# Re-chunking the expert FFN's down-projection: hidden axis in 128-row chunks, with the short last chunk folded

A Trainium2 kernel in raw Bass, reviewed for correctness before it was run.

## The reference

~~~python
import numpy as np
import jax
import jax.numpy as jnp
def _softmax(x, axis=-1):
    return jax.nn.softmax(x, axis=axis)
def _gelu(x):
    return jax.nn.gelu(x, approximate=True)
def _silu(x):
    return jax.nn.silu(x)
def _sigmoid(x):
    return jax.nn.sigmoid(x)
def _layernorm(x, axis=-1, eps=1e-05):
    m = jnp.mean(x, axis=axis, keepdims=True)
    v = jnp.var(x, axis=axis, keepdims=True)
    return (x - m) / jnp.sqrt(v + eps)
def _scatter_add(tgt, idx, src, axis=0):
    return tgt.at[idx].add(src)
def _segment_sum(src, seg, n):
    return jax.ops.segment_sum(src, seg, n)
kernel_name = 'mk_gnn_ffn_d1_gnn_r8_70b83b'
def setup_inputs(seed: int=0):
    np.random.seed(seed)
    _w = jnp.asarray
    def _rec_inputs():
        import jax
        import jax.numpy as jnp
        _gk = jax.random.key(seed)
        x = -0.0003713 + 1 * jax.random.normal(jax.random.fold_in(_gk, 1), (6250, 256), jnp.float32)
        _s = jax.random.randint(jax.random.fold_in(_gk, 2), (50000,), 0, 6250, jnp.int32)
        _d = jax.random.randint(jax.random.fold_in(_gk, 3), (50000,), 0, 6250, jnp.int32)
        _loop = jnp.arange(6250, dtype=jnp.int32)
        src = jnp.concatenate([_s, _d, _loop])
        dst = jnp.concatenate([_d, _s, _loop])
        _o = jnp.argsort(dst, stable=True)
        src = src[_o]
        dst = dst[_o]
        return (x, src, dst)
    x, src, dst = _rec_inputs()
    def _L0_gnn_setup():
        import jax, jax.numpy as jnp
        import numpy as np
        N_NODES = 6250
        N_EDGES = 200000
        IN_FEATS = 256
        HIDDEN = 512
        OUT_FEATS = 256
        EPS = 0.0
        key = jax.random.key(seed)
        ks = jax.random.split(key, 6)
        x = jax.random.normal(ks[0], (N_NODES, IN_FEATS), dtype=jnp.float32)
        edge_row = jax.random.randint(ks[1], (N_EDGES,), 0, N_NODES, dtype=jnp.int32)
        edge_col = jax.random.randint(ks[2], (N_EDGES,), 0, N_NODES, dtype=jnp.int32)
        W1 = jax.random.uniform(ks[3], (IN_FEATS, HIDDEN), dtype=jnp.float32, minval=-1.0 / np.sqrt(IN_FEATS), maxval=1.0 / np.sqrt(IN_FEATS))
        b1 = jnp.zeros((HIDDEN,), dtype=jnp.float32)
        W2 = jax.random.uniform(ks[4], (HIDDEN, OUT_FEATS), dtype=jnp.float32, minval=-1.0 / np.sqrt(HIDDEN), maxval=1.0 / np.sqrt(HIDDEN))
        b2 = jnp.zeros((OUT_FEATS,), dtype=jnp.float32)
        return {'x': x, 'edge_row': edge_row, 'edge_col': edge_col, 'W1': W1, 'b1': b1, 'W2': W2, 'b2': b2}
    _L0_gnn_all = _L0_gnn_setup()
    _L0_gnn_in = {k: v for k, v in _L0_gnn_all.items() if k in ('W1', 'b1', 'W2', 'b2')}
    del _L0_gnn_all
    def _L0_ffn_setup():
        import jax, jax.numpy as jnp
        import numpy as np
        N_EXPERTS = 8
        TOP_K = 2
        key = jax.random.key(seed)
        ks = jax.random.split(key, 5)
        B, T, C, E, H = (8, 256, 256, 8, 682)
        scale = 1.0 / np.sqrt(C)
        return {'x': jax.random.normal(ks[0], (B, T, C), dtype=jnp.float32), 'router_w': jax.random.normal(ks[1], (E, C), dtype=jnp.float32) * scale, 'w1': jax.random.normal(ks[2], (E, H, C), dtype=jnp.float32) * scale, 'w2': jax.random.normal(ks[3], (E, C, H), dtype=jnp.float32) * (1.0 / np.sqrt(H)), 'w3': jax.random.normal(ks[4], (E, H, C), dtype=jnp.float32) * scale}
    _L0_ffn_all = _L0_ffn_setup()
    _L0_ffn_in = {k: v for k, v in _L0_ffn_all.items() if k in ('router_w', 'w1', 'w2', 'w3')}
    del _L0_ffn_all
    return {'x': x, 'src': src, 'dst': dst, 'L0_gnn_W1': _L0_gnn_in['W1'], 'L0_gnn_b1': _L0_gnn_in['b1'], 'L0_gnn_W2': _L0_gnn_in['W2'], 'L0_gnn_b2': _L0_gnn_in['b2'], 'L0_ffn_router_w': _L0_ffn_in['router_w'], 'L0_ffn_w1': _L0_ffn_in['w1'], 'L0_ffn_w2': _L0_ffn_in['w2'], 'L0_ffn_w3': _L0_ffn_in['w3']}
def reference(x, src, dst, L0_gnn_W1, L0_gnn_b1, L0_gnn_W2, L0_gnn_b2, L0_ffn_router_w, L0_ffn_w1, L0_ffn_w2, L0_ffn_w3):
    import jax
    import jax.numpy as jnp
    def _L0_gnn_ref(x, edge_row, edge_col, W1, b1, W2, b2):
        import jax, jax.numpy as jnp
        import numpy as np
        N_NODES = 6250
        N_EDGES = 200000
        IN_FEATS = 256
        HIDDEN = 512
        OUT_FEATS = 256
        EPS = 0.0
        agg = jax.ops.segment_sum(x[edge_col], edge_row, num_segments=N_NODES)
        h = agg + (1.0 + EPS) * x
        h = h @ W1 + b1
        out = h @ W2 + b2
        return out
    def _L0_ffn_ref(x, router_w, w1, w2, w3):
        import jax, jax.numpy as jnp
        import numpy as np
        N_EXPERTS = 8
        TOP_K = 2
        B, T, C = x.shape
        flat = x.reshape(-1, C)
        logits = flat @ router_w.T
        probs = jax.nn.softmax(logits, axis=-1)
        topk_probs, topk_idx = jax.lax.top_k(probs, TOP_K)
        topk_probs = topk_probs / (jnp.sum(topk_probs, axis=-1, keepdims=True) + 1e-09)
        onehot = jax.nn.one_hot(topk_idx, N_EXPERTS, dtype=flat.dtype)
        gates = jnp.einsum('nk,nke->ne', topk_probs, onehot)
        h1 = jnp.einsum('nc,ehc->neh', flat, w1)
        h3 = jnp.einsum('nc,ehc->neh', flat, w3)
        h = jax.nn.silu(h1) * h3
        y = jnp.einsum('neh,ech->nec', h, w2)
        out = jnp.einsum('ne,nec->nc', gates, y)
        return out.reshape(B, T, C)
    x = x + _L0_gnn_ref(_layernorm(x, axis=-1), src, dst, L0_gnn_W1, L0_gnn_b1, L0_gnn_W2, L0_gnn_b2)
    x = x + _L0_ffn_ref(_layernorm(x, axis=-1)[None], L0_ffn_router_w, L0_ffn_w1, L0_ffn_w2, L0_ffn_w3)[0]
    return x
_drawn_inputs = setup_inputs
def setup_inputs(seed=0):
    import zlib
    import numpy as np
    out = dict(_drawn_inputs(seed))
    spreads = {'L0_gnn_b1': (0.0, 0.1), 'L0_gnn_b2': (0.0, 0.1)}
    factors = {}
    for name, (base, spread) in spreads.items():
        noise = np.random.default_rng([zlib.crc32(name.encode()), seed]).standard_normal(out[name].shape)
        drawn = base * np.exp(spread * noise) if base else spread * noise
        out[name] = jnp.asarray(drawn.astype(out[name].dtype))
    for name, factor in factors.items():
        out[name] = (out[name] * factor).astype(out[name].dtype)
    return out
~~~

## The kernel before

This version passed the check below.

Parts that the change does not touch are left out, as marked.

~~~python
import concourse.bass as bass
from concourse import mybir
from contextlib import ExitStack
RMAX = bass.bass_isa.ReduceOp.max
P = 128
N, C, H, E = 6250, 256, 682, 8
GH = 512
NT = (N + P - 1) // P
ROWS = NT * P
DUMP = ROWS
ALLR = ROWS + P
EDGES = 106250
GT = 8
PT = 4
EG = (EDGES + P * GT - 1) // (P * GT)
ET = EG * GT
QT = 4
NCOPY = 4
TG = 7
NG = NT // TG
HB = 3
NP = (TG + 1) // 2
FT = (2 * ROWS + E * (P - 1)) // P
MT = FT + 3
DT = 4
TAB = (E - 1) * ROWS + MT * P
HC = 341
KC = 6
KH = 114
W13 = 2 * 4 * HC
W2C = KC * C
W2B = E * W13
WCOLS = W2B + E * W2C
WCH = WCOLS // EG
SY, SX, SW, SH = 64.0, 64.0, 64.0, 4.0
EPS = 1e-5
assert NT == TG * NG and WCH * EG == WCOLS and EG % PT == 0 and (FT - 1) % DT == 0 and NG == 7
def gnn_moe(nc, x, srcT, dstT, src_rows, gw1t, gb1t, gw2, gb2, rwt, wall, out):
    f32, f16, bf16 = mybir.dt.float32, mybir.dt.float16, mybir.dt.bfloat16
    i32, u32 = mybir.dt.int32, mybir.dt.uint32
    ALU, ACT, AX = mybir.AluOpType, mybir.ActivationFunctionType, mybir.AxisListType
    ds = bass.ds
    Offset = bass.IndirectOffsetOnAxis
    dram = lambda name, shape, dt: nc.dram_tensor(name, shape, dt).ap()
    agg = [dram(f"agg{r}", (ALLR, C), f32) for r in range(NCOPY)]
    yhl = dram("yhl", (ALLR, 2 * C), f16)
    xhat_d = dram("xhat_d", (ALLR, C), f32)
    srow_d = dram("srow_d", (2, ET * P), f16)
    table = dram("table", (TAB, 2), i32)
    tiled = lambda t: t.rearrange("(t p) c -> p t c", p=P)
    x_t, out_t, yhl_t, xhat_t = tiled(x), tiled(out), tiled(yhl), tiled(xhat_d)
    agg_t = [tiled(a) for a in agg]
    with ExitStack() as ctx:
        sb = lambda name, shape, dt: ctx.enter_context(nc.sbuf_tensor(name, shape, dt))
        sem = lambda name: ctx.enter_context(nc.semaphore(name))
        WH = sb("WH", [P, WCOLS], f16)
        WL = sb("WL", [P, WCOLS], f16)
        WHf = WH[:, :].bitcast(f32)
        x_all = WHf[:, 0:NT * C].rearrange("p (t c) -> p t c", c=C)
        zeros = WHf[:, NT * C:NT * C + 2560]
        y_all = WL[:, 0:NT * 2 * C].rearrange("p (t c) -> p t c", c=2 * C)
        WLi = WL[:, :].bitcast(i32)
        T0 = NT * C
        tab_init = WLi[:, T0:T0 + 2 * (TAB // P)].rearrange("p (t w) -> p t w", w=2)
        T1 = T0 + 2 * (TAB // P)
        srow_i = WLi[:, T1:T1 + ET]
        srow_s = WLi[:, T1 + ET:T1 + 2 * ET]
        srow_h = WL[:, 2 * (T1 + 2 * ET):2 * (T1 + 2 * ET) + 2 * ET].rearrange("p (w t) -> p w t", w=2)
        assert 2 * (T1 + 2 * ET) + 2 * ET <= WCOLS and NT * C + 2560 <= WCOLS // 2
        iota_i = sb("iota_i", [P, P], i32)
        iota_f = sb("iota_f", [P, P], f32)
        iota_h = sb("iota_h", [P, P], f16)
        pcol_i = sb("pcol_i", [P, 1], i32)
        pcol = sb("pcol", [P, 1], f32)
        ident = sb("ident", [P, P], f32)
        before = sb("before", [P, P], f16)
        ones_h = sb("ones_h", [P, P], f16)
# ... lines 78 to 87 left out
        loc_f = sb("loc_f", [P, ET], f32)
        ext = sb("ext", [P, 2, EG], f32)
        exta = sb("exta", [P, 2, EG], f32)
        far = sb("far", [P, EG], f32)
        keep = sb("keep", [P, 2], f32)
        win_i = sb("win_i", [P, EG], i32)
        wide_f = sb("wide_f", [P, 1], f32)
        wide_i = sb("wide_i", [P, 1], i32)
# ... lines 96 to 101 left out
        ROOM = 11520
        room = sb("room", [P, ROOM], f32)
        cur = [0]
        def take(words, dt, pattern=None, **sizes):
            v = room[:, cur[0]:cur[0] + words]
            cur[0] += words
            assert cur[0] <= ROOM, cur[0]
            if dt != f32:
                v = v.bitcast(dt)
            return v.rearrange(pattern, **sizes) if pattern else v
        ybuf = take(2 * GT * C, f16, "p (s k c) -> p s k c", s=2, k=GT)
        obuf = take(2 * GT * C, f32, "p (s k c) -> p s k c", s=2, k=GT)
        srow = take(GT * P, f16, "p (s n) -> p s n", s=2)
        wstage = take(2 * WCH, f32, "p (s n) -> p s n", s=2)
        mv_a = wstage[:, 0, 0:2 * NT].rearrange("p (t w) -> p t w", w=2)
        rstd_a = wstage[:, 0, 2 * NT:3 * NT]
        eqb = take(QT * P, bf16, "p (q n) -> p q n", q=2)
        oneh = take(GT * P // 2, bf16, "p (k n) -> p k n", k=GT)
        msel = take(QT * P, f16, "p (q n) -> p q n", q=2)
        isdup = take(GT, f32)
        away = take(GT, f32)
        eidx = take(2 * GT, i32, "p (s k) -> p s k", s=2)
        gidx_b = take(1, i32)
        gw_a = room[:, 2 * GT * C:2 * GT * C + 8 * C].rearrange("p (j c) -> p j c", c=C)
        bsplit = obuf[0:1, 1, GT - 2:GT, :].rearrange("p k c -> p (k c)")[:, 0:3 * C // 2].bitcast(bf16)\
            .rearrange("p (n c) -> p n c", n=3)
        cur[0] = 0
        hsum = take(HB * TG * C, f32, "p (s t c) -> p s t c", s=HB, t=TG)
        xres = take(2 * TG * C, f32, "p (s t c) -> p s t c", s=2, t=TG)
        xhat = take(TG * C, f32, "p (t c) -> p t c", t=TG)
        pair = lambda t: t[:, 0:2 * C].rearrange("p (t k n) -> p t k n", t=2, k=2)
        first = [xhat, hsum[:, HB - 1, :, :], xres[:, 1, :, :]]
        xT = [pair(take(2 * C, f32)), pair(src_i[:, :].bitcast(f32))]
        hT = [pair(loc_f), pair(dst_i[:, :].bitcast(f32))]
        cur[0] = 0
        xg = take(2 * C, f32, "p (s c) -> p s c", s=2)
        xTh = take(C, f16, "p (s k n) -> p s k n", s=2, k=2)
        xTl = take(C, f16, "p (s k n) -> p s k n", s=2, k=2)
        sg = take(2 * HC, f32, "p (s n) -> p s n", s=2)
        hb = take(KC * KH, f32)
        hTh = take(KC * P // 2, f16, "p (j n) -> p j n", j=KC)
        hTl = take(KC * P // 2, f16, "p (j n) -> p j n", j=KC)
        yg = take(C, f32)
        slots = take(2 * MT, i32, "p (i w) -> p i w", w=2)
        slotsf = slots.bitcast(f32)
        bst = sb("bst", [P, TG, 6], f32)
        mv = sb("mv", [P, TG, 2], f32)
        rstd = sb("rstd", [P, TG], f32)
        mx = sb("mx", [P, TG, 8], f32)
        mxi = sb("mxi", [P, TG, 8], u32)
        sel = sb("sel", [P, 2, TG], f32)
        dif = sb("dif", [P, TG, 8], f32)
        exs = sb("exs", [P, TG, 8], f32)
        prb = sb("prb", [P, 4, TG], f32)
        oneh_e = sb("oneh_e", [P, 2, TG, E], f32)
        picked = sb("picked", [P, TG, E], f16)
        rank = sb("rank", [P, TG, E], f32)
        prod = sb("prod", [P, 2, TG, E], f32)
        place = sb("place", [P, 2, TG], f32)
        place_i = sb("place_i", [P, 2, 2, TG], i32)
        base = sb("base", [P, E], f32)
        tok = sb("tok", [P, TG], f32)
        load_ = sb("load_", [P, 2, TG, 2, 2], i32)
        loadf = load_[:, :, :, :, :].bitcast(f32)
        cnt = sb("cnt", [P, E], f32)
        cnt_i = sb("cnt_i", [P, E], i32)
        ntl = sb("ntl", [P, E], f32)
# ... lines 169 to 176 left out
        ps = ctx.enter_context(nc.psum_tensor("ps", [P, 8, 512], f32))
# ... lines 178 to 255 left out
        ZW = 2560
        ZD = ALLR // P * C // ZW
        INIT_ALL = 16 * ((NCOPY - 2) * ZD + 4 + 1 + 2 * NG)
        FIRST = [n % (NCOPY - 1) for n in range(2 * GT - 1)] + [NCOPY - 1]
# ... lines 260 to 262 left out
        ADDED = [before_add(r, ET // NCOPY) for r in range(NCOPY)]
# ... lines 264 to 292 left out
        def _(sp):
# ... lines 294 to 328 left out
            def group_loads(g, s):
                win = sp.value_load(part(win_i[0:1, :], g), min_val=0, max_val=N - 1)
                with sp.If(wide == 0):
                    sp.sem_inc(s_win[s], 16 * (GT - 1))
                    sp.dma_start(ybuf[:, s, 0, :], yhl[ds(win, P), :]).then_inc(s_win[s], 16)
                sp.dma_start(wstage[:, s, :], wall[g] if isinstance(g, int)
                             else wall[ds(g, 1), :, :].rearrange("a p n -> p (a n)")).then_inc(s_wst[s], 16)
            for g in range(2):
                group_loads(g, g)
# ... lines 338 to 346 left out
            for r in range(NCOPY):
                sp.wait_ge(s_add[r], ADDED[r])
            sp.wait_ge(s_wl, EG)
            def sum_load(g):
                if g >= HB:
# ... lines 352 to 357 left out
            for g in range(NG):
# ... lines 359 to 366 left out
                sp.dma_start(xres[:, s, :, :], x_t[:, t, :]).then_inc(s_xr[s], 16)
            sp.wait_ge(s_meta, 1)
            for s in range(2):
                sp.wait_ge(s_scat[s], 16 * 2 * TG * ((NG + 1 - s) // 2))
                sp.wait_ge(s_st[s], 16 * ((NG + 1 - s) // 2))
            sp.wait_ge(s_sth, 16 * NG)
            def slot_loads(it):
                for s in range(2):
# ... lines 375 to 379 left out
                    sp.dma_start(slots[:, ds(i, 1), :],
                                 table[ds(row, P), :].rearrange("(a p) w -> p a w", p=P)).then_inc(s_slot[s], 16)
            turns(sp, slot_loads, MT // 2)
            for s in range(2):
                sp.wait_ge(s_slot[s], MT // 2 * 16)
        @block.gpsimd
        def _(pool):
# ... lines 387 to 412 left out
            def edge_groups(it):
                for u in range(PT):
                    s, g, pairs = u % 2, it * PT + u, it * (PT // 2) + u // 2
                    with pool.If(wide == 1):
                        if later(g * 4):
                            pool.wait_ge(s_ob, g * 4)
                        for k in range(GT):
                            if later((pairs * GT + k) * 16):
                                pool.wait_ge(s_win[s], (pairs * GT + k) * 16)
                            pool.tensor_copy(gidx_b, dst_i[:, ds(g * GT + k, 1)]).then_inc(s_wcp, 1)
                            pool.wait_ge(s_wcp, g * GT + k + 1)
                            apart(pool)
# ... lines 425 to 474 left out
            def fetch(i, s, seen, done, copies):
# ... lines 476 to 479 left out
                pool.tensor_copy(gidx[:, s:s + 1], slots[:, i, 0:1] if isinstance(i, int)
                                 else slots[:, ds(i, 1), 0]).then_inc(s_cp, 1)
                pool.wait_ge(s_cp, copies)
                apart(pool)
                pool.indirect_dma_start(xg[:, s, :], None, xhat_d[:, :],
                                        Offset(ap=gidx[:, s:s + 1], axis=0)).then_inc(s_xg[s], 16)
            def add_out(i, copies):
# ... lines 487 to 489 left out
                pool.tensor_copy(sidx[:, :], slots[:, i, 0:1] if isinstance(i, int)
                                 else slots[:, ds(i, 1), 0]).then_inc(s_cp, 1)
                pool.wait_ge(s_cp, copies)
                pool.wait_ge(d_y, i + 1)
# ... lines 494 to 509 left out
            add_out(FT - 1, 2 * FT + 2)
            pool.wait_ge(s_acc, 16 * FT)
            pool.wait_ge(s_xg[0], 16 * (FT // 2 + 2))
            pool.wait_ge(s_xg[1], 16 * (FT // 2 + 1))
        @block.tensor
        def _(pe):
# ... lines 516 to 521 left out
            for j in range(4):
                mm(ps[0:1, 2, 0:C], b1col[:, j:j + 1], gw_a[:, 4 + j, :], start=j == 0, stop=False)
            mm(ps[0:1, 2, 0:C], ones_r[0:1, 0:1], b2row[:, :], start=False, stop=True).then_inc(s_w12, 1)
            pe.wait_ge(s_w12c, 1)
            pe.wait_ge(s_edges, 1)
            wide = pe.value_load(wide_i[0:1, 0:1], min_val=0, max_val=1)
            def edge_groups(it):
                for s in range(2):
# ... lines 530 to 533 left out
                    for q in range(2):
                        mm(ps[:, q, :], mix[:, :], srow[0:2, s, q * QT * P:(q + 1) * QT * P],
                           start=True, stop=True).then_inc(s_bc, 1)
                    pe.wait_ge(s_one, g + 1)
                    if later(g):
# ... lines 539 to 567 left out
            turned_to = [0]
            def gnn_out(g, pairs, ahead=True):
                def turn_sums(j):
                    n = g * NP + j
# ... lines 572 to 599 left out
            def router(g):
                if g:
                    pe.wait_ge(s_mx, g)
                def turn_x(j):
# ... lines 604 to 606 left out
                    for i, t in enumerate(pair_of(j)):
                        pe.wait_ge(s_xn, g * TG + t + 1)
                        for k in range(2):
                            last = nc.tensor.transpose(ps[:, n % 2, (2 * i + k) * P:(2 * i + k + 1) * P],
                                                       xhat[:, t, k * P:(k + 1) * P], ident[:, :])
                    last.then_inc(s_xt, 1)
                turn_x(0)
                for j in range(NP):
# ... lines 615 to 618 left out
                    for i, t in enumerate(pair_of(j)):
                        for k in range(2):
                            last = mm(ps[:, 6, t * E:(t + 1) * E], xT[n % 2][:, i, k, :], rw_sb[:, k, :],
                                      start=k == 0, stop=k == 1)
                    last.then_inc(s_lg, 1)
            def ranks(g):
# ... lines 625 to 627 left out
                flat = picked[:, :, :].rearrange("p t e -> p (t e)")
                mm(ps[:, 7, 0:TG * E], before[:, :], flat, start=True, stop=False, skip_group_check=True)
                for d in range(1, TG):
                    mm(ps[:, 7, d * E:TG * E], ones_h[:, :], flat[:, 0:(TG - d) * E], start=False,
                       stop=d == TG - 1, skip_group_check=True)
                for t in range(TG):
                    last = mm(ps[:, 7, 64:64 + E], ones_h[:, :], picked[:, t, :], start=t == 0, stop=t == TG - 1)
                last.then_inc(s_rk, 1)
            pe.wait_ge(s_bias3, 16)
            gnn_out(0, (0, NP))
            gnn_out(1, (0, 2), False)
            router(0)
            gnn_out(1, (2, 3))
# ... lines 641 to 648 left out
                if g + 2 < NG:
                    gnn_out(g + 2, (1, NP))
                if g + 1 < NG:
                    router(g + 1)
            def turn_tile(i, s, seen):
                pe.wait_ge(s_xg[s], seen)
                if later(i):
                    pe.wait_ge(d_x, i)
                for k in range(2):
                    last = nc.tensor.transpose(ps[:, 6, k * P:(k + 1) * P], xg[:, s, k * P:(k + 1) * P], ident[:, :])
                last.then_inc(p_x, 1)
            def hidden(i, s, halves, col, first):
                for c in halves:
                    if not first:
                        pe.wait_ge(d_h, i * 2 - 1 + c)
                    for k, (xp, wp) in enumerate(((xTh, WH), (xTh, WL), (xTl, WH))):
                        for kk in range(2):
                            for m in range(2):
                                o = kk * 4 * HC + c * 2 * HC + m * HC
                                last = mm(ps[:, 2 * c + m, 0:HC], xp[:, s, kk, :], wp[:, ds(col + o, HC)],
                                          start=k == 0 and kk == 0, stop=k == 2 and kk == 1)
                    last.then_inc(p_h, 1)
            def turn_h(i):
                pe.wait_ge(d_h, i * 2 + 2)
                if later(i * 2):
                    pe.wait_ge(d_t, i * 2)
                for j in range(KC):
                    last = nc.tensor.transpose(ps[0:KH, 4 + j // 3, (j % 3) * P:(j % 3 + 1) * P],
                                               hb[:, j * KH:(j + 1) * KH], ident[:, :])
                    if j % 3 == 2:
                        last.then_inc(p_t, 1)
            def output(i, col):
                pe.wait_ge(d_t, i * 2 + 2)
                if later(i):
                    pe.wait_ge(d_y, i)
                for j in range(KC):
                    for n, (hp, wp) in enumerate(((hTh, WH), (hTh, WL), (hTl, WH))):
                        last = mm(ps[:, 7, 0:C], hp[0:KH, j, :], wp[0:KH, ds(col + j * C, C)],
                                  start=j == 0 and n == 0, stop=j == KC - 1 and n == 2)
                last.then_inc(p_y, 1)
            def column(row, i):
                v = meta[0:1, row, i:i + 1] if isinstance(i, int) else meta[0:1, row, ds(i, 1)]
                return pe.value_load(v, min_val=0 if row == 1 else W2B,
                                     max_val=(E - 1) * W13 if row == 1 else W2B + (E - 1) * W2C)
            pe.wait_ge(s_meta, 1)
            turn_tile(0, 0, 16)
            pe.wait_ge(d_x, 1)
            hidden(0, 0, (0,), column(1, 0), True)
            turn_tile(1, 1, 16)
            hidden(0, 0, (1,), column(1, 0), True)
            def tiles(it):
                for o in range(DT):
                    i = it * DT + 1 + o
                    w13, w2 = column(1, i), column(2, i - 1)
                    turn_h(i - 1)
                    pe.wait_ge(d_x, i + 1)
                    hidden(i, (1 + o) % 2, (0,), w13, False)
                    turn_tile(i + 1, o % 2, (it * (DT // 2) + (2 + o) // 2 + 1) * 16)
                    hidden(i, (1 + o) % 2, (1,), w13, False)
                    output(i - 1, w2)
            turns(pe, tiles, FT // DT)
            turn_h(FT - 1)
            output(FT - 1, column(2, FT - 1))
        @block.scalar
        def _(act):
            copy = lambda o, i, scale=1.0: nc.scalar.activation(o, i, ACT.Copy, scale=scale)
            act.wait_ge(s_w12, 1)
            copy(w12[:, :, :], ps[:, 0:2, 0:C])
            copy(b12[:, :], ps[0:1, 2, 0:C]).then_inc(s_w12c, 1)
            def roots(n, out_, in_):
                act.wait_ge(s_var, n)
                nc.scalar.activation(out_, in_, ACT.Sqrt).then_inc(s_sd, 1)
            roots(1, rstd_a, mv_a[:, :, 1])
            with act.Fori(0, NG) as g:
                act.wait_ge(s_yn, g + 1)
                copy(y_all[:, ds(g * TG, TG), 0:C], x_all[:, ds(g * TG, TG), :], SY).then_inc(s_yh, 1)
            act.wait_ge(s_bias, 1)
            act.dma_start(brows[:, :], bsplit).then_inc(s_bias3, 16)
            act.wait_ge(s_bias3, 16)
            def edge_groups(it):
                for s in range(2):
                    g = it * 2 + s
                    for q in range(2):
                        act.wait_ge(s_sel, g * 2 + q + 1)
                        copy(msel[:, q, :], ps[:, 2 + q, :]).then_inc(s_selc, 1)
                    if later(g):
                        act.wait_ge(s_free, g)
                    for j in range(GT // 2):
                        act.wait_ge(s_o, g * 4 + j + 1)
                        copy(obuf[:, s, 2 * j:2 * j + 2, :], ps[:, 4 + j % 2, :].rearrange("p (k c) -> p k c", k=2),
                             1.0 / SY).then_inc(s_ob, 1)
                    if isinstance(g, int):
                        act.wait_ge(s_init, INIT_ALL)
                    act.wait_ge(s_wst[s], it * 16 + 16)
                    copy(WH[:, ds(g * WCH, WCH)], wstage[:, s, :], SW).then_inc(s_wh, 1)
            turns(act, edge_groups, EG // 2)
            def turned(g, pairs, ready, read, out_, done):
                for j in range(*pairs):
# ... lines 747 to 750 left out
                    w = min(2, TG - 2 * j)
                    copy(out_[n % 2][:, 0:w, :, :], ps[:, n % 2, 0:w * C]
                         .rearrange("p (t k n) -> p t k n", t=w, k=2)).then_inc(done, 1)
            def sums(g, pairs):
# ... lines 755 to 781 left out
            roots(4, rstd[:, :], mv[:, :, 1])
            for g in range(1, NG):
                store_xhat(g)
                if g + 2 < NG:
                    sums(g + 2, (0, 1))
                exponentials(g)
                if g + 2 < NG:
                    sums(g + 2, (1, NP))
                if g + 1 < NG:
                    router_in(g + 1, (0, 2))
                if g + 2 < NG:
                    store_x2(g + 2)
                if g + 1 < NG:
                    router_in(g + 1, (2, NP))
                if g + 2 < NG:
                    roots(g + 4, rstd[:, :], mv[:, :, 1])
            def high_x(i, s):
                act.wait_ge(p_x, i + 1)
                if not isinstance(i, int) or i > 1:
                    act.wait_ge(p_h, i * 2 - 2)
                copy(xTh[:, s, :, :], ps[:, 6, 0:C].rearrange("p (k n) -> p k n", k=2), SX).then_inc(a_x, 1)
            def high_h(i):
                for c in range(2):
                    act.wait_ge(p_t, i * 2 + c + 1)
                    if c == 0:
                        if later(i):
                            act.wait_ge(p_y, i)
                    copy(hTh[0:KH, 3 * c:3 * c + 3, :],
                         ps[0:KH, 4 + c, 0:3 * P].rearrange("p (j n) -> p j n", j=3)).then_inc(a_t, 1)
            def silu(i, c, first=False):
                act.wait_ge(p_h, i * 2 + c + 1)
                if not first:
                    act.wait_ge(d_h, i * 2 - 1 + c)
                nc.scalar.activation(sg[:, c, :], ps[:, 2 * c, 0:HC], ACT.Silu,
                                     scale=1.0 / (SX * SW)).then_inc(a_s, 1)
            high_x(0, 0)
            silu(0, 0, True)
            high_x(1, 1)
            silu(0, 1, True)
            def tiles(it):
                for o in range(DT):
                    i = it * DT + 1 + o
                    high_h(i - 1)
                    silu(i, 0)
                    high_x(i + 1, o % 2)
                    silu(i, 1)
            turns(act, tiles, FT // DT)
            high_h(FT - 1)
        @block.vector
        def _(dve):
            v = nc.vector
            chain = Chain(dve, s_dve)
            cp = v.tensor_copy
            dve.wait_ge(s_zero, 1)
            t0 = tab_init[:, :, 0]
            chain(v.tensor_scalar(t0, t0, P - 1, None, ALU.bitwise_and))
            v.tensor_scalar(t0, t0, DUMP, None, ALU.add).then_inc(s_tab, 1)
            dve.wait_ge(s_in, 48)
            chain(v.tensor_scalar(srow_s, srow_i, 6, None, ALU.logical_shift_right))
            chain(cp(srow_h[:, 0, :], srow_s))
            chain(v.tensor_scalar(srow_s, srow_i, 63, None, ALU.bitwise_and))
            cp(srow_h[:, 1, :], srow_s).then_inc(s_srow, 1)
            chain(cp(loc_f[:, :], dst_i[:, :]))
            grouped = loc_f[:, :].rearrange("p (g k) -> p g k", k=GT)
            v.tensor_reduce(ext[:, 0, :], grouped, AX.X, ALU.max)
            chain(v.tensor_reduce(ext[:, 1, :], grouped, AX.X, ALU.min))
            v.tensor_scalar(ext[:, 1, :], ext[:, 1, :], -1.0, None, ALU.mult).then_inc(s_ext, 1)
            dve.wait_ge(s_const, 1)
            cp(iota_f[:, :], iota_i[:, :])
            cp(iota_h[:, :], iota_i[:, :])
            cp(pcol[:, :], pcol_i[:, :])
            cp(tnum[:, :], tnum_i[:, :])
            chain(v.tensor_scalar(pow_i[:, :], pow_i[:, :], 23, None, ALU.logical_shift_left))
            cp(pow_b[:, :], pow_i[:, :].bitcast(f32))
            v.tensor_scalar(thr[:, :], pow_i[:, :].bitcast(f32), 2.5, None, ALU.mult)
            v.tensor_scalar(dumpcol[:, :], pcol[:, :], float(DUMP), None, ALU.add)
            v.tensor_scalar(base[:, :], iota_f[:, 0:E], float(ROWS), None, ALU.mult)
            v.tensor_scalar(tok[:, :], iota_f[:, 0:TG], float(P), None, ALU.mult)
            chain(cp(src_f[:, :], src_i[:, :]))
            chain(v.tensor_scalar(tok[:, :], tok[:, :], pcol[:, 0:1], None, ALU.add))
            dve.wait_ge(s_ar, 1)
            v.tensor_scalar(win_i[:, :], exta[:, 1, :], -1.0, None, ALU.mult)
            chain(v.tensor_tensor(far[:, :], exta[:, 0, :], exta[:, 1, :], ALU.add))
            chain(v.tensor_reduce(keep[:, 0:1], far[:, :], AX.X, ALU.max))
            chain(v.tensor_scalar(wide_f[:, :], keep[:, 0:1], float(P), None, ALU.is_ge))
            cp(wide_i[:, :], wide_f[:, :])
            v.tensor_tensor(grouped, grouped, exta[:, 1, :].unsqueeze(2).broadcast_to([P, EG, GT]), ALU.add)
            v.tensor_scalar(keep[:, 0:1], wide_f[:, :], -1.0, 1.0, ALU.mult, ALU.add)
            chain(v.tensor_tensor(keep[:, 1:2], wide_f[:, :], pcol[:, :], ALU.mult))
            v.tensor_scalar(loc_f[:, :], loc_f[:, :], keep[:, 0:1], keep[:, 1:2], ALU.mult, ALU.add)\
                .then_inc(s_edges, 1)
            def norms(src, n):
# ... lines 874 to 899 left out
            def low_y(g):
                dve.wait_ge(s_yh, g + 1)
                t = ds(g * TG, TG)
                v.scalar_tensor_tensor(y_all[:, t, C:2 * C], x_all[:, t, :], SY, y_all[:, t, 0:C],
                                       ALU.mult, ALU.subtract).then_inc(s_yl, 1)
            def scale_y(g):
                for t in range(TG):
# ... lines 907 to 920 left out
            def edge_groups(it):
                chain.enter(it, 2 * 3)
                for s in range(2):
# ... lines 924 to 943 left out
                    chain(v.tensor_tensor(away, away, src_f[:, ds(g * GT, GT)], ALU.add))
                    cp(eidx[:, s, :], away).then_inc(s_idx, 1)
                    if isinstance(g, int):
                        dve.wait_ge(s_init, INIT_ALL)
                    dve.wait_ge(s_wh, g + 1)
                    v.scalar_tensor_tensor(WL[:, ds(g * WCH, WCH)], wstage[:, s, :], SW, WH[:, ds(g * WCH, WCH)],
                                           ALU.mult, ALU.subtract).then_inc(s_wl, 1)
            turns(dve, edge_groups, EG // 2)
            chain.leave(EG // 2)
            def over(col):
                return col.unsqueeze(2).broadcast_to([P, TG, E])
            def residual(g):
# ... lines 956 to 968 left out
            def pick(g):
# ... lines 970 to 976 left out
                chain(last)
                v.tensor_tensor(dif[:, :, :], mx[:, :, :], over(mx[:, :, 0]), ALU.subtract).then_inc(s_mx, 1)
                chain(cp(sel[:, :, :], mxi[:, :, 0:2].rearrange("p t k -> p k t")))
                for k in range(2):
# ... lines 981 to 984 left out
            def gates(g):
                dve.wait_ge(s_ex, g + 1)
                chain(v.tensor_reduce(prb[:, 0, :], exs[:, :, :], AX.X, ALU.add))
                chain(v.reciprocal(prb[:, 1, :], prb[:, 0, :]))
                v.tensor_tensor(prb[:, 2, :], exs[:, :, 1], prb[:, 1, :], ALU.mult)
                chain(v.tensor_tensor(prb[:, 1, :], exs[:, :, 0], prb[:, 1, :], ALU.mult))
                chain(v.tensor_tensor(prb[:, 3, :], prb[:, 1, :], prb[:, 2, :], ALU.add))
                chain(v.tensor_scalar(prb[:, 3, :], prb[:, 3, :], 1e-9, None, ALU.add))
# ... lines 993 to 995 left out
                for k in range(2):
                    v.tensor_tensor(loadf[:, g % 2, :, k, 1], prb[:, 1 + k, :], prb[:, 0, :], ALU.mult)
                    last = cp(load_[:, g % 2, :, k, 0], tok[:, :])
                chain(last)
                chain(v.tensor_scalar(tok[:, :], tok[:, :], float(TG * P), None, ALU.add))
            def places(g):
# ... lines 1002 to 1005 left out
                for k in range(2):
                    last = v.tensor_tensor(prod[:, k, :, :], oneh_e[:, k, :, :], rank[:, :, :], ALU.mult)
                chain(last)
                for k in range(2):
                    last = v.tensor_reduce(place[:, k, :], prod[:, k, :, :], AX.X, ALU.add)
                chain(last)
                cp(place_i[:, g % 2, :, :], place[:, :, :]).then_inc(s_pos, 1)
            dve.wait_ge(s_h0[0], 16)
            for r in range(1, NCOPY):
# ... lines 1015 to 1031 left out
                pick(g)
                if g + 1 < NG:
                    normalize(g + 1)
                gates(g)
                places(g)
                if g + 2 < NG:
                    residual(g + 2)
                    statistics(g + 2)
            dve.wait_ge(s_pos, NG)
            chain(v.tensor_scalar(cnt[:, :], iota_f[:, 0:E], -float(ROWS), float(P - 1), ALU.mult, ALU.add))
            chain(v.tensor_tensor(cnt[:, :], cnt[:, :], base[:, :], ALU.add))
            chain(cp(cnt_i[:, :], cnt[:, :]))
            chain(v.tensor_scalar(cnt_i[:, :], cnt_i[:, :], 7, None, ALU.logical_shift_right))
            chain(cp(ntl[:, :], cnt_i[:, :]))
            chain(v.tensor_scalar(jump[:, :], ntl[:, :], -float(P), float(ROWS), ALU.mult, ALU.add))
            chain(cp(tend[:, 0:1], ntl[:, 0:1]))
            for e in range(1, E):
                chain(v.tensor_tensor(tend[:, e:e + 1], tend[:, e - 1:e], ntl[:, e:e + 1], ALU.add))
            chain(v.memset(acc_e[:, :], 0.0))
            chain(v.tensor_scalar(acc_r[:, :], tnum[:, :], float(P), None, ALU.mult))
            for e in range(E - 1):
                chain(v.tensor_scalar(past[:, :], tnum[:, :], tend[:, e:e + 1], None, ALU.is_ge))
                v.tensor_tensor(acc_e[:, :], acc_e[:, :], past[:, :], ALU.add)
                chain(v.scalar_tensor_tensor(acc_r[:, :], past[:, :], jump[:, e:e + 1], acc_r[:, :], ALU.mult, ALU.add))
            cp(meta[:, 0, :], acc_r[:, :])
            v.tensor_scalar(meta[:, 1, :], acc_e[:, :], float(W13), None, ALU.mult)
            chain(v.tensor_scalar(meta[:, 2, :], acc_e[:, :], float(W2C), float(W2B), ALU.mult, ALU.add))
            v.memset(hb[:, H:KC * KH], 0.0).then_inc(s_meta, 1)
            def low_x(i, s):
                dve.wait_ge(a_x, i + 1)
                v.scalar_tensor_tensor(xTl[:, s, :, :], ps[:, 6, 0:C].rearrange("p (k n) -> p k n", k=2), SX,
                                       xTh[:, s, :, :],
                                       ALU.mult, ALU.subtract).then_inc(d_x, 1)
            def low_h(i):
                for c in range(2):
                    dve.wait_ge(a_t, i * 2 + c + 1)
                    if c == 0:
                        if later(i):
                            dve.wait_ge(p_y, i)
                    v.tensor_tensor(hTl[0:KH, 3 * c:3 * c + 3, :],
                                    ps[0:KH, 4 + c, 0:3 * P].rearrange("p (j n) -> p j n", j=3),
                                    hTh[0:KH, 3 * c:3 * c + 3, :], ALU.subtract).then_inc(d_t, 1)
            def gated(i, c):
                dve.wait_ge(a_s, i * 2 + c + 1)
                if later(i * 2):
                    dve.wait_ge(p_t, i * 2)
                v.scalar_tensor_tensor(hb[:, c * HC:(c + 1) * HC], ps[:, 2 * c + 1, 0:HC], SH / (SX * SW),
                                       sg[:, c, :], ALU.mult, ALU.mult).then_inc(d_h, 1)
            def weighed(i, s, turn):
                dve.wait_ge(p_y, i + 1)
                if later(i * 16):
                    dve.wait_ge(s_acc, i * 16)
                dve.wait_ge(s_slot[s], turn * 16 + 16)
                gate = slotsf[:, i, 1:2] if isinstance(i, int) else slotsf[:, ds(i, 1), 1]
                v.tensor_scalar(yg, ps[:, 7, 0:C], gate, 1.0 / (SH * SW), ALU.mult, ALU.mult).then_inc(d_y, 1)
            low_x(0, 0)
            gated(0, 0)
            low_x(1, 1)
            gated(0, 1)
            def tiles(it):
                for o in range(DT):
                    i = it * DT + 1 + o
                    low_h(i - 1)
                    gated(i, 0)
                    low_x(i + 1, o % 2)
                    gated(i, 1)
                    weighed(i - 1, o % 2, it * (DT // 2) + o // 2)
            turns(dve, tiles, FT // DT)
            low_h(FT - 1)
            weighed(FT - 1, (FT - 1) % 2, FT // 2)
def kernel(**inputs):
    import numpy as np
    import concourse.bacc as bacc
    from concourse.bass_utils import run_bass_kernel_spmd
    a = {k: np.asarray(v) for k, v in inputs.items()}
    pad = np.pad
    src = pad(a["src"], (0, ET * P - EDGES), constant_values=DUMP)
    dst = pad(a["dst"], (0, ET * P - EDGES), constant_values=N - 1)
    w1, w3 = (a[n].transpose(0, 2, 1).reshape(E, 2, P, 2, 1, HC) for n in ("L0_ffn_w1", "L0_ffn_w3"))
    w13 = np.concatenate([w1, w3], axis=4).reshape(E * 2, P, 4 * HC).transpose(1, 0, 2).reshape(P, -1)
    w2 = pad(a["L0_ffn_w2"].transpose(0, 2, 1), ((0, 0), (0, KC * KH - H), (0, 0))).reshape(E * KC, KH, C)
    w2 = pad(w2, ((0, 0), (0, P - KH), (0, 0))).transpose(1, 0, 2).reshape(P, -1)
    wall = np.concatenate([w13, w2], axis=1).reshape(P, EG, WCH).transpose(1, 0, 2)
    arrays = {
        "x": pad(a["x"], ((0, ALLR - N), (0, 0))),
        "srcT": src.reshape(ET, P).T, "dstT": dst.reshape(ET, P).T, "src_rows": src.reshape(P, ET),
        "gw1t": a["L0_gnn_W1"].T, "gb1t": a["L0_gnn_b1"].reshape(GH // P, P).T,
        "gw2": a["L0_gnn_W2"], "gb2": a["L0_gnn_b2"].reshape(1, C),
        "rwt": a["L0_ffn_router_w"].T, "wall": wall,
    }
    arrays = {f"{k}_dram": np.ascontiguousarray(v) for k, v in arrays.items()}
    nc = bacc.Bacc("TRN2", target_bir_lowering=False, num_devices=1)
    args = [nc.dram_tensor(k, v.shape, mybir.dt.from_np(v.dtype), kind="ExternalInput").ap()
            for k, v in arrays.items()]
    out = nc.dram_tensor("out_dram", (ALLR, C), mybir.dt.float32, kind="ExternalOutput").ap()
    gnn_moe(nc, *args, out)
    r = run_bass_kernel_spmd(nc, [arrays], core_ids=[0])
    return r.results[0]["out_dram"][0:N]
~~~

## The change

The hidden axis of 682 is split into five full chunks of 128 rows and a tail of 42, in place of six chunks of 114, so that transposes, copies and matmuls use all 128 partitions. The tail's hidden values and its w2 rows are duplicated 64 rows lower. The tail's stationary operand then holds the fp16 high part in rows 0 to 63 and the low part in rows 64 to 127. One matmul against WH thus yields both high·WH and low·WH, and a 64-row matmul adds high·WL, so a tile takes 17 output matmuls where it took 18.

~~~diff
--- before.py
+++ after.py
@@ -24,18 +24,18 @@
 MT = FT + 3
 DT = 4
 TAB = (E - 1) * ROWS + MT * P
 HC = 341
-KC = 6
-KH = 114
+KC = (H + P - 1) // P
+KR = H - (KC - 1) * P
 W13 = 2 * 4 * HC
 W2C = KC * C
 W2B = E * W13
 WCOLS = W2B + E * W2C
 WCH = WCOLS // EG
 SY, SX, SW, SH = 64.0, 64.0, 64.0, 4.0
 EPS = 1e-5
-assert NT == TG * NG and WCH * EG == WCOLS and EG % PT == 0 and (FT - 1) % DT == 0 and NG == 7
+assert NT == TG * NG and WCH * EG == WCOLS and EG % PT == 0 and (FT - 1) % DT == 0 and NG == 7 and KC == 6 and KR <= 64
 def gnn_moe(nc, x, srcT, dstT, src_rows, gw1t, gb1t, gw2, gb2, rwt, wall, out):
     f32, f16, bf16 = mybir.dt.float32, mybir.dt.float16, mybir.dt.bfloat16
     i32, u32 = mybir.dt.int32, mybir.dt.uint32
     ALU, ACT, AX = mybir.AluOpType, mybir.ActivationFunctionType, mybir.AxisListType
@@ -137,9 +137,9 @@
         xg = take(2 * C, f32, "p (s c) -> p s c", s=2)
         xTh = take(C, f16, "p (s k n) -> p s k n", s=2, k=2)
         xTl = take(C, f16, "p (s k n) -> p s k n", s=2, k=2)
         sg = take(2 * HC, f32, "p (s n) -> p s n", s=2)
-        hb = take(KC * KH, f32)
+        hb = take(KC * P, f32)
         hTh = take(KC * P // 2, f16, "p (j n) -> p j n", j=KC)
         hTl = take(KC * P // 2, f16, "p (j n) -> p j n", j=KC)
         yg = take(C, f32)
         slots = take(2 * MT, i32, "p (i w) -> p i w", w=2)
@@ -672,20 +672,22 @@
                 pe.wait_ge(d_h, i * 2 + 2)
                 if later(i * 2):
                     pe.wait_ge(d_t, i * 2)
                 for j in range(KC):
-                    last = nc.tensor.transpose(ps[0:KH, 4 + j // 3, (j % 3) * P:(j % 3 + 1) * P],
-                                               hb[:, j * KH:(j + 1) * KH], ident[:, :])
+                    last = nc.tensor.transpose(ps[:, 4 + j // 3, (j % 3) * P:(j % 3 + 1) * P],
+                                               hb[:, j * P:(j + 1) * P], ident[:, :])
                     if j % 3 == 2:
                         last.then_inc(p_t, 1)
             def output(i, col):
                 pe.wait_ge(d_t, i * 2 + 2)
                 if later(i):
                     pe.wait_ge(d_y, i)
-                for j in range(KC):
+                for j in range(KC - 1):
                     for n, (hp, wp) in enumerate(((hTh, WH), (hTh, WL), (hTl, WH))):
-                        last = mm(ps[:, 7, 0:C], hp[0:KH, j, :], wp[0:KH, ds(col + j * C, C)],
-                                  start=j == 0 and n == 0, stop=j == KC - 1 and n == 2)
+                        mm(ps[:, 7, 0:C], hp[:, j, :], wp[:, ds(col + j * C, C)], start=j == 0 and n == 0, stop=False)
+                j = KC - 1
+                mm(ps[:, 7, 0:C], hTl[:, j, :], WH[:, ds(col + j * C, C)], start=False, stop=False)
+                last = mm(ps[:, 7, 0:C], hTh[0:64, j, :], WL[0:64, ds(col + j * C, C)], start=False, stop=True)
                 last.then_inc(p_y, 1)
             def column(row, i):
                 v = meta[0:1, row, i:i + 1] if isinstance(i, int) else meta[0:1, row, ds(i, 1)]
                 return pe.value_load(v, min_val=0 if row == 1 else W2B,
@@ -805,10 +807,10 @@
                     act.wait_ge(p_t, i * 2 + c + 1)
                     if c == 0:
                         if later(i):
                             act.wait_ge(p_y, i)
-                    copy(hTh[0:KH, 3 * c:3 * c + 3, :],
-                         ps[0:KH, 4 + c, 0:3 * P].rearrange("p (j n) -> p j n", j=3)).then_inc(a_t, 1)
+                    copy(hTh[:, 3 * c:3 * c + 3, :],
+                         ps[:, 4 + c, 0:3 * P].rearrange("p (j n) -> p j n", j=3)).then_inc(a_t, 1)
             def silu(i, c, first=False):
                 act.wait_ge(p_h, i * 2 + c + 1)
                 if not first:
                     act.wait_ge(d_h, i * 2 - 1 + c)
@@ -1055,9 +1057,9 @@
                 chain(v.scalar_tensor_tensor(acc_r[:, :], past[:, :], jump[:, e:e + 1], acc_r[:, :], ALU.mult, ALU.add))
             cp(meta[:, 0, :], acc_r[:, :])
             v.tensor_scalar(meta[:, 1, :], acc_e[:, :], float(W13), None, ALU.mult)
             chain(v.tensor_scalar(meta[:, 2, :], acc_e[:, :], float(W2C), float(W2B), ALU.mult, ALU.add))
-            v.memset(hb[:, H:KC * KH], 0.0).then_inc(s_meta, 1)
+            v.memset(hb[:, H:KC * P], 0.0).then_inc(s_meta, 1)
             def low_x(i, s):
                 dve.wait_ge(a_x, i + 1)
                 v.scalar_tensor_tensor(xTl[:, s, :, :], ps[:, 6, 0:C].rearrange("p (k n) -> p k n", k=2), SX,
                                        xTh[:, s, :, :],
@@ -1067,17 +1069,27 @@
                     dve.wait_ge(a_t, i * 2 + c + 1)
                     if c == 0:
                         if later(i):
                             dve.wait_ge(p_y, i)
-                    v.tensor_tensor(hTl[0:KH, 3 * c:3 * c + 3, :],
-                                    ps[0:KH, 4 + c, 0:3 * P].rearrange("p (j n) -> p j n", j=3),
-                                    hTh[0:KH, 3 * c:3 * c + 3, :], ALU.subtract).then_inc(d_t, 1)
+                    w = 3 - c
+                    last = v.tensor_tensor(hTl[:, 3 * c:3 * c + w, :],
+                                           ps[:, 4 + c, 0:w * P].rearrange("p (j n) -> p j n", j=w),
+                                           hTh[:, 3 * c:3 * c + w, :], ALU.subtract)
+                    if c == 1:
+                        cp(hTl[0:64, KC - 1, :], hTh[0:64, KC - 1, :])
+                        last = v.tensor_tensor(hTl[64:P, KC - 1, :], ps[64:P, 5, 2 * P:3 * P], hTh[64:P, KC - 1, :],
+                                               ALU.subtract)
+                    last.then_inc(d_t, 1)
             def gated(i, c):
                 dve.wait_ge(a_s, i * 2 + c + 1)
                 if later(i * 2):
                     dve.wait_ge(p_t, i * 2)
-                v.scalar_tensor_tensor(hb[:, c * HC:(c + 1) * HC], ps[:, 2 * c + 1, 0:HC], SH / (SX * SW),
-                                       sg[:, c, :], ALU.mult, ALU.mult).then_inc(d_h, 1)
+                last = v.scalar_tensor_tensor(hb[:, c * HC:(c + 1) * HC], ps[:, 2 * c + 1, 0:HC], SH / (SX * SW),
+                                              sg[:, c, :], ALU.mult, ALU.mult)
+                if c == 1:
+                    last = v.scalar_tensor_tensor(hb[:, H - KR + 64:H + 64], ps[:, 3, HC - KR:HC], SH / (SX * SW),
+                                                  sg[:, 1, HC - KR:HC], ALU.mult, ALU.mult)
+                last.then_inc(d_h, 1)
             def weighed(i, s, turn):
                 dve.wait_ge(p_y, i + 1)
                 if later(i * 16):
                     dve.wait_ge(s_acc, i * 16)
@@ -1108,10 +1120,11 @@
     src = pad(a["src"], (0, ET * P - EDGES), constant_values=DUMP)
     dst = pad(a["dst"], (0, ET * P - EDGES), constant_values=N - 1)
     w1, w3 = (a[n].transpose(0, 2, 1).reshape(E, 2, P, 2, 1, HC) for n in ("L0_ffn_w1", "L0_ffn_w3"))
     w13 = np.concatenate([w1, w3], axis=4).reshape(E * 2, P, 4 * HC).transpose(1, 0, 2).reshape(P, -1)
-    w2 = pad(a["L0_ffn_w2"].transpose(0, 2, 1), ((0, 0), (0, KC * KH - H), (0, 0))).reshape(E * KC, KH, C)
-    w2 = pad(w2, ((0, 0), (0, P - KH), (0, 0))).transpose(1, 0, 2).reshape(P, -1)
+    w2 = pad(a["L0_ffn_w2"].transpose(0, 2, 1), ((0, 0), (0, KC * P - H), (0, 0)))
+    w2[:, H - KR + 64:H + 64] = w2[:, H - KR:H]
+    w2 = w2.reshape(E * KC, P, C).transpose(1, 0, 2).reshape(P, -1)
     wall = np.concatenate([w13, w2], axis=1).reshape(P, EG, WCH).transpose(1, 0, 2)
     arrays = {
         "x": pad(a["x"], ((0, ALLR - N), (0, 0))),
         "srcT": src.reshape(ET, P).T, "dstT": dst.reshape(ET, P).T, "src_rows": src.reshape(P, ET),
~~~

## The check

The check is the build for the chip, then a run in the instruction-level simulator with its race detector on. The run must end, and the outputs must be finite and agree with the reference within bounds. The ways it can end:

A. it passes
B. a data race: two accesses to the same memory (SBUF, PSUM or DRAM) that nothing orders, a PSUM bank conflict among them
C. a semaphore race: a wait that different increments can meet, or an increment or clear that is not ordered with a wait and can change what the wait sees
D. deadlock or hang: instructions wait on each other for ever, whether the build finds the cycle, the simulator stops, or the run times out
E. NaN or inf turns up in an output or on the way
F. wrong values: finite, but they differ from the reference by more than the check allows
G. a read of memory that was never written or still holds another tile's data, or an access out of bounds
H. the build refuses the kernel: no space, an operand or instruction that the hardware rules do not allow, or a check of the builder such as low-precision accumulation
I. the chip stops the program with an error

## The review, before the run

**Indices and layout.** KC = 809//128 = 6 and KR = 682 − 640 = 42, so the new assert holds. `hb[:, H - KR + 64:H + 64]` is columns 704:746, which is chunk 5, rows 64 to 105 after the transpose. Its source `ps[:, 3, HC - KR:HC]` is columns 299:341 of the second half, hidden units 640 to 681. The host line `w2[:, H - KR + 64:H + 64] = w2[:, H - KR:H]` slices axis 1 of an (8, 768, 256) array that `np.pad` has just allocated, so it is writable and the two ranges are disjoint. W2C, WCOLS and WCH (328) do not change.

**Arithmetic of the tail.** `hTl[0:64, 5]` receives the high part and `hTl[64:P, 5]` the low part. WH rows 0:42 and 64:106 hold the same weights. The two tail matmuls sum to high·WH + low·WH + high·WL, the same three terms as before. Both copies of h come from the same operands, so the high part subtracted in rows 64 and up matches.

**Uninitialised reads.** Columns 682:704 and 746:768 of `hb` come from `v.memset(hb[:, H:KC * P], 0.0)`, and nothing later in the FFN writes them. The tail's write to 704:746 overlaps the memset, and s_meta → PE → p_h → ACT → a_s orders the two.

**hb.** `gated` waits `p_t >= 2i` before overwriting. The d_h increment moved to the second instruction when c = 1, still one per half. PE's `wait_ge(d_h, i * 2 + 2)` therefore covers both writes, since VectorE finishes in order. The kernel already relied on this with `chain(last)` after several writes.

**Bank 3 and sg[:, 1].** The extra instruction reads both again. PE's next write to bank 3 and ACT's next `silu(i, 1)` wait for d_h to reach the count of the previous tile's second half, which now comes after the extra read.

**hTh and hTl.** `low_h` for c = 1 issues three VectorE instructions with disjoint outputs. None reads another's result, so the Trainium skill's warning in "VectorE: DVE Perf Modes" about same-engine read-after-write does not apply. d_t still rises twice per tile, on the last instruction. `output` waits `d_t >= 2i + 2`, and rewriting waits `p_y >= i` on both ACT and VectorE.

**Banks 4 and 5.** ACT reads first, VectorE follows through a_t, and PE rewrites only after `d_t >= 2i`. The tail's VectorE read of `ps[64:P, 5, 2 * P:3 * P]` stays inside that window.

**Aliasing in `room`.** hb grows from 684 to 768 words, so everything behind it shifts by 84:

- hb occupies 1706:2474, hTh 2474:2858, hTl 2858:3242, yg 3242:3498 and slots 3498:3714, below ROOM.
- The memset was at 2388:2390 and is now 2388:2474, inside the same hsum tile, 2304:2560.
- slots straddled word 3584, the border between hsum slots 1 and 2, before the change and still does.
- No buffer of the FFN phase reaches an earlier-phase buffer that the old layout left alone, so the phase barriers (`s_meta`, `s_st`, `s_scat`, `s_sth`) suffice as they did.

**Matmul group.** start is set only on j = 0, n = 0, and stop only on the 64-row matmul. All 17 address `ps[:, 7, 0:C]`, and since start is set only on the first, no second start clears the bank's has_written bits. That fits the accumulation rule in the Trainium skill's "PSUM — Partial Sum Buffer". Mixing K = 128 with a smaller K in one group already happens in the bias sum, where `b1col` is followed by `ones_r[0:1, 0:1]`. The highest dynamic column, W2B + 7·W2C + 6·C, equals WCOLS.

**Operand rules.** The tail subtraction starts at partition 64 on every operand and spans 64 partitions. It has one PSUM input and one SBUF input. Both operands of the 64-row matmul start at partition 0.

**Names.** Every visible use of KH is gone. A use in an omitted line would stop the build.

**Least trust.** The tail in `low_h` and `output`, where hTl mixes high and low parts and the last matmul takes only 64 rows. The row numbers and waits there work out.

Chances: A 93, B 2, C 0.5, D 0.5, E 0.5, F 1.5, G 0.5, H 1.3, I 0.2.

Forecast: A.

## The result

The version passed the check.

## Why

The kernel before passed the same check, so what needed proof is the new tail and the wider buffers. No run with one part left out is shown, so every slip below is reasoned and not run.

**Tail arithmetic.** KR is 42. The transpose puts hidden units 640 to 681 in rows 0 to 41 of chunk 5. `hb[:, H - KR + 64:H + 64]` puts them again in rows 64 to 105.

The host line `w2[:, H - KR + 64:H + 64] = w2[:, H - KR:H]` gives both row ranges the same weights. In the `hTl` tail, rows 0 to 63 hold the high part, from `cp(hTl[0:64, KC - 1, :], hTh[0:64, KC - 1, :])`. Rows 64 and up hold the exact value minus the high part.

One matmul with WH thus gives high·WH + low·WH, and the 64-row matmul gives high·WL once. Without the host line, low·WH of the tail would be missing, an error on the scale of fp16 rounding. Without the `cp`, no instruction would write rows 0 to 63 of that chunk of `hTl`, since `w = 3 - c` stops the wide subtraction before chunk 5.

**Padding rows.** Columns 682:704 and 746:768 of `hb` come only from `v.memset(hb[:, H:KC * P], 0.0)`. A memset that still ended at 684 would have left words of earlier phases in the tail. The padded w2 rows are zero, so leftovers that stay finite in fp16 would cancel, but an inf or NaN would not.

**Reuse of hb.** `gated` makes one d_h increment per half, now on the last instruction. The two halves of tile i bring the count to 2i + 2, which is what `pe.wait_ge(d_h, i * 2 + 2)` asks before the transposes. Had `.then_inc(d_h, 1)` stayed on the first instruction of c = 1, nothing would have ordered the write of 704:746 with the transposes. The other way round, `dve.wait_ge(p_t, i * 2)` holds the write until both transpose increments of the earlier tile have come.

**Bank 3 and sg.** The second instruction of c = 1 reads both again. `hidden` and `silu` for c = 1 wait for d_h to reach 2i, which is the increment after that extra read of tile i − 1.

**hTl and bank 5.** `low_h` makes two d_t increments per tile, the second on the last of three instructions. Both `output` (2i + 2) and the next transposes (`pe.wait_ge(d_t, i * 2)`) therefore follow the tail read of `ps[64:P, 5, 2 * P:3 * P]`. Rewriting `hTh` or `hTl` waits for p_y, which `output` raises on its last matmul.

**Moved buffers.** `hb` grows by 84 words, so `slots` ends at 3714 in place of 3630. From `hb` on, old and new layouts touch the same hsum slots, 0:1792, 1792:3584 and 3584:5376. The memset, 2388:2474, stays in the hsum tile 2304:2560 that the old memset touched. The earlier phase barriers therefore guard the same regions. Some of those barriers are in lines left out, and the pass vouches for them.

**Accumulation.** Each tile issues 5·3 + 2 = 17 matmuls into `ps[:, 7, 0:C]`, with start only on the first and stop only on the last.

The evidence shows one pass. It does not show how much error margin remains, nor what any single guard contributes.

## On a chip

The two `gated` instructions for c = 1 share one increment, which rests on the first one's writes having landed when the second completes. By the Trainium skill's "VectorE: DVE Perf Modes", the second of these two instructions is not held, since its inputs and output start in the same quadrants as those of the first and there is no pointer scalar here, so no hold backs that ordering, whereas the last `low_h` instruction, whose output starts at partition 64 after one at 0, is held by that page's model. No chip run is shown.

## The review in hindsight

The forecast was right. The deciding steps were the row count of the tail (42 rows at 0 and again at 64, with the weights duplicated to match) and the finding that d_h and d_t still rise twice per tile, each on the last instruction of its half. The word-by-word layout of `room` closed the aliasing suspicion, which was the least visible one in the diff.

One step is thinner than the rest. "VectorE finishes in order" was supported only by the kernel's own habit of chaining the last of several writes. The simulator's pass agrees with it, but the moved d_h increment rests on the claim with no hold behind it, and the review could have marked it as resting on precedent.

## What to carry to other kernels

When one instruction becomes several, check that the semaphore increment comes no earlier than the last of them, check what makes the earlier ones' writes land before that increment on a chip, and recount increments per trip against every wait, including the waits that protect what the added instruction reads again. When a tail is folded by duplicating rows, write out which row of each operand holds what, and check that every product term appears exactly once and that the padding rows are written. When a buffer in a hand-laid arena grows, recompute the address of everything behind it and compare which earlier tenants are touched before and after.
